# A change to a kernel

A Trainium2 kernel in raw Bass. Each change is traced through the code before it is run; then its result is given, and at the end why.

## The inputs

From the reference program:

~~~python
kernel_name = 'mk_cond_resid_d2_seqx_r2_6278c0'
_drawn_inputs = setup_inputs
def setup_inputs(seed: int=0):
    np.random.seed(seed)
    _w = jnp.asarray
    def _rec_inputs():
        import jax
        import jax.numpy as jnp
        _rk = jax.random.key(seed)
        x = -7.109e-05 + 0.9999 * jax.random.normal(jax.random.fold_in(_rk, 1), (32, 128, 2048), jnp.float32)
        _lenS = 128 - jax.random.randint(jax.random.fold_in(_rk, 7), (32,), 0, max(1, 128 // 4) + 1, jnp.int32)
        _lenS2 = 128 - jax.random.randint(jax.random.fold_in(_rk, 8), (32,), 0, max(1, 128 // 4) + 1, jnp.int32)
        itok_B_0_15 = jax.random.randint(jax.random.fold_in(_rk, 11), (32,), 0, 16, jnp.int32)
        itok_B_3_7 = jax.random.randint(jax.random.fold_in(_rk, 12), (32,), 3, 8, jnp.int32)
        return (x, itok_B_0_15, itok_B_3_7)
    x, itok_B_0_15, itok_B_3_7 = _rec_inputs()
    def _L0_cond_setup():
        import jax, jax.numpy as jnp
        import numpy as np
        B, C, T = (64, 128, 2048)
        S, D = (16, 128)
        key = jax.random.key(seed)
        k1, k2, k3 = jax.random.split(key, 3)
        x = jax.random.normal(k1, (B, C, T), dtype=jnp.float32)
        condition = jax.random.randint(k2, (B,), 0, S, dtype=jnp.int64)
        bound = float(np.sqrt(6.0 / C))
        weights = jax.random.uniform(k3, (S, C, D), dtype=jnp.float32, minval=-bound, maxval=bound)
        return {'x': x, 'condition': condition, 'weights': weights}
    _L0_cond_all = _L0_cond_setup()
    _L0_cond_in = {k: v for k, v in _L0_cond_all.items() if k in ('weights',)}
    del _L0_cond_all
    def _L1_cond_setup():
        import jax, jax.numpy as jnp
        import numpy as np
        MAX_LORAS, OUT, IN = (8, 2048, 2048)
        B, S = (4, 1024)
        key = jax.random.key(seed)
        k1, k2, k3 = jax.random.split(key, 3)
        x = jax.random.normal(k1, (B, S, IN), dtype=jnp.float32)
        weight = jax.random.normal(k2, (MAX_LORAS, OUT, IN), dtype=jnp.float32) * 0.02
        adapter_ids = jax.random.randint(k3, (B,), 0, MAX_LORAS, dtype=jnp.int32)
        return {'x': x, 'weight': weight, 'adapter_ids': adapter_ids}
    _L1_cond_all = _L1_cond_setup()
    _L1_cond_in = {k: v for k, v in _L1_cond_all.items() if k in ('weight',)}
    del _L1_cond_all
    return {'x': x, 'itok_B_0_15': itok_B_0_15, 'itok_B_3_7': itok_B_3_7, 'L0_cond_weights': _L0_cond_in['weights'], 'L1_cond_weight': _L1_cond_in['weight']}
def setup_inputs(seed=0):
    import zlib
    import numpy as np
    out = dict(_drawn_inputs(seed))
    spreads = {}
    factors = {}
    for name, (base, spread) in spreads.items():
        noise = np.random.default_rng([zlib.crc32(name.encode()), seed]).standard_normal(out[name].shape)
        drawn = base * np.exp(spread * noise) if base else spread * noise
        out[name] = jnp.asarray(drawn.astype(out[name].dtype))
    for name, factor in factors.items():
        out[name] = (out[name] * factor).astype(out[name].dtype)
    return out
~~~

## The kernel

This version passes the check below. Lines that stand in the diff are not repeated here, as marked.

~~~python
from contextlib import ExitStack
import concourse.bass as bass
from concourse import mybir
F32 = mybir.dt.float32
F32R = mybir.dt.float32r
I32 = mybir.dt.int32
ALU = mybir.AluOpType
COPY = mybir.ActivationFunctionType.Copy
AX_X = mybir.AxisListType.X
ds = bass.ds
P = 128
B = 32
T = 2048
NC = 512
CHUNKS = T // NC
STEPS = CHUNKS * B
KB = T // P
SQ = 32
QUAD = P // SQ
PIECES = 4
# ... lines 21 to 27 stand in the diff
    ctx = ExitStack()
    with ctx:
        def sb(name, shape, dt=F32):
            return ctx.enter_context(nc.sbuf_tensor(name, shape, dt))
        def ps(name, shape):
            return ctx.enter_context(nc.psum_tensor(name, shape, F32))
        def sem(name):
            return ctx.enter_context(nc.semaphore(name))
        y_dram = nc.dram_tensor("y_scratch", (B, P, T), F32, kind="Internal").ap()
        w_high = sb("w_high", [P, 2 * WBUF], F32R)
        w_low = sb("w_low", [P, 2 * WBUF], F32R)
        w_nat = [sb(f"w_nat{s}", [P, OA * PF]) for s in range(2)]
        w_turn = sb("w_turn", [P, KP * NC])
        y_high = [sb(f"y_high{s}", [P, KB * P], F32R) for s in range(2)]
# ... lines 42 to 73 stand in the diff
        sort_mm = sem("sort_mm")
        group_tables = sem("group_tables")
# ... lines 76 to 85 stand in the diff
        y_high_made = sem("y_high_made")
        y_raw_made = sem("y_raw_made")
        y_split = sem("y_split")
        y_stored = sem("y_stored")
        gemm_done = sem("gemm_done")
# ... lines 91 to 107 stand in the diff
                    sp.wait_ge(w_turned, q * PIECES + m + 1)
                    for b in range(QUAD):
# ... lines 110 to 115 stand in the diff
            nc.gpsimd.iota(chunk_seq.rearrange("p (c b) -> p c b", b=B), [[256, CHUNKS], [1, B]], channel_multiplier=0,
                           allow_small_or_imprecise_dtypes=True).then_inc(consts_made, 1)
            nc.gpsimd.iota(counting, [[1, P]], channel_multiplier=0,
                           allow_small_or_imprecise_dtypes=True).then_inc(consts_made, 1)
            nc.gpsimd.iota(part_i[:], [[0, 1]], channel_multiplier=1).then_inc(consts_made, 1)
            pool.wait_ge(consts_made, 1)
# ... lines 122 to 230 stand in the diff
        def _(dve):
            done = [0]
            def link(instruction):
                done[0] += 1
                instruction.then_inc(sort_step, 1)
                dve.wait_ge(sort_step, done[0])
            dve.sem_inc(w_turned, 2)
            nc.vector.memset(cols[:], 0.0).then_inc(sort_step, 1)
            done[0] = 1
            dve.wait_ge(consts_made, 5)
            nc.vector.tensor_scalar(seq_i[:], part_i[:], B - 1, None, ALU.bitwise_and).then_inc(sort_step, 1)
            nc.vector.tensor_scalar(quad_i[:], part_i[:], P - B, None, ALU.bitwise_and).then_inc(sort_step, 1)
            done[0] += 2
# ... lines 244 to 348 stand in the diff
                blocks = seq[s][:].rearrange("c (m j r) -> c m r j", m=PIECES, r=KP)
                for k in range(KB):
                    last = nc.tensor.matmul(y_ps[:, k * P:(k + 1) * P], blocks[:, k // KP, k % KP, :], a0[s][:],
# ... lines 352 to 359 stand in the diff
                    if k % KP == 0:
                        pe.wait_ge(w_ready, q * PIECES + (k // KP + 1))
                    ys = y_high[s][:, k * P:(k + 1) * P]
                    nc.tensor.matmul(out_ps[s][:], ys, w_high[:, ds(at + k * NC, NC)], start=(k == 0), stop=False)
                    nc.tensor.matmul(out_ps[s][:], ys, w_low[:, ds(at + k * NC, NC)], start=False, stop=False)
                pe.wait_ge(y_split, t + 1)
                for k in range(KB):
                    ys = y_low[s][:, k * P:(k + 1) * P]
                    last = nc.tensor.matmul(out_ps[s][:], ys, w_high[:, ds(at + k * NC, NC)],
# ... lines 369 to 386 stand in the diff
    import concourse.bacc as bacc
    from concourse.bass_utils import run_bass_kernel_spmd
    nc = bacc.Bacc("TRN2", target_bir_lowering=False, num_devices=1, dynamic_dma_scratch_size=1024)
    arrays, args = {}, []
    for name in _INS:
        a = np.ascontiguousarray(inputs[name])
        arrays[f"in_{name}"] = a
        args.append(nc.dram_tensor(f"in_{name}", a.shape, mybir.dt.from_np(a.dtype), kind="ExternalInput").ap())
    args.append(nc.dram_tensor("out", (B, P, T), F32, kind="ExternalOutput").ap())
    build(nc, *args)
    r = run_bass_kernel_spmd(nc, [arrays], core_ids=[0])
    return r.results[0]["out"]
~~~

## The check

Each version is built for the chip and then run in the instruction-level simulator with its race detector on. The run must end, and the outputs must be finite and agree with the reference within bounds. A version can fail by a data race, a semaphore race, a deadlock, NaN or inf, wrong values, a read of memory that it has not written, or a refusal by the build. The simulator fills memory that was never written with NaN and refuses most reads of bytes that still belong to an earlier tile.

## Change 1, to the kernel above

~~~diff
--- before.py
+++ after.py
@@ -21,7 +21,9 @@
 KP = KB // PIECES
 PF = SQ * KP
 OA = NC // SQ
+TURN = 6
 WBUF = KB * NC
+HALF = KP * NC // 2
 MAXQ = 32
 DMA = 16
 def build(nc, x, cond, adapter, w0, w1, out):
@@ -42,32 +44,32 @@
         y_low = [sb(f"y_low{s}", [P, KB * P], F32R) for s in range(2)]
         seq = [sb(f"seq{s}", [P, T]) for s in range(2)]
         y_raw = sb("y_raw", [P, KB * P])
+        ring = [*seq, y_raw]
         a0 = [sb(f"a0_{s}", [P, P]) for s in range(2)]
         out_sb = [sb(f"out_sb{s}", [P, NC]) for s in range(2)]
         ident_zero = sb("ident_zero", [P, (2 * CHUNKS - 1) * P])
         ident = ident_zero[:, (CHUNKS - 1) * P:CHUNKS * P]
         chunk_seq, counting, key_row, not_before, at_step, own, before, before_group, hot = (
             y_raw[:, i * P:(i + 1) * P] for i in range(9))
-        at_group, past_group = hot[:, 0:MAXQ], hot[:, MAXQ:2 * MAXQ]
+        by_group = hot[:, 0:2 * MAXQ]
         part_i = sb("part_i", [P, 1], I32)
         seq_i = sb("seq_i", [P, 1], I32)
         quad_i = sb("quad_i", [P, 1], I32)
         ids_row = sb("ids_row", [P, B], I32)
         cond_i = sb("cond_i", [B, 1], I32)
         cols = sb("cols", [P, 16])
-        COL = {n: i for i, n in enumerate(
-            ["seq", "quad", "cond", "column", "key", "group_key", "rank", "start", "first", "row", "first_row",
-             "first_quad", "group", "group2", "one"])}
-        def col(name):
-            return cols[:, COL[name]:COL[name] + 1]
-        step_tab = sb("step_tab", [1, 3 * STEPS], I32)
-        group_of = sb("group_of", [1, STEPS], I32)
-        buffer_of = sb("buffer_of", [1, STEPS], I32)
-        group_tab = sb("group_tab", [1, 3 * MAXQ + 1], I32)
+        COLS = ["seq", "cond", "result", "group", "first_row", "first_eye", "one",
+                "quad", "key", "group_key", "rank", "start", "first", "row", "eye", "group2"]
+        def col(first, last=None):
+            return cols[:, COLS.index(first):COLS.index(last or first) + 1]
+        SEQ, COND, RESULT, GROUP = range(4)
+        step_tab = sb("step_tab", [4, STEPS], I32)
+        buffer_tab = sb("buffer_tab", [4, STEPS], I32)
+        ROW, EYE, FREE = range(3)
+        group_tab = sb("group_tab", [3, 2 * MAXQ + 2], I32)
         y_ps = ps("y_ps", [P, KB * P])
         out_ps = [ps(f"out_ps{s}", [P, NC]) for s in range(2)]
-        sort_ps = out_ps[1]
-        GROUP_PS, STEP_PS, OF_PS, TAB_PS = 0, 4, 4, 4
+        group_ps, step_ps, group_tab_ps = out_ps[1][:, 0:1], out_ps[1][0:4, P:2 * P], out_ps[1][0:3, 2 * P:2 * P + 2 * MAXQ]
         ids_loaded = sem("ids_loaded")
         consts_made = sem("consts_made")
         sort_step = sem("sort_step")
@@ -76,10 +78,12 @@
         step_tables = sem("step_tables")
         w_loaded = [sem(f"w_loaded{s}") for s in range(2)]
         w_diag = sem("w_diag")
+        w_half_turned = sem("w_half_turned")
         w_turned = sem("w_turned")
         w_rounded = sem("w_rounded")
         w_ready = sem("w_ready")
         seq_loaded = [sem(f"seq_loaded{s}") for s in range(2)]
+        y_loaded = [sem(f"y_loaded{r}") for r in range(3)]
         a_loaded = [sem(f"a_loaded{s}") for s in range(2)]
         a_ready = sem("a_ready")
         y_made = sem("y_made")
@@ -91,17 +95,20 @@
         out_free = sem("out_free")
         out_stored = [sem(f"out_stored{s}") for s in range(2)]
         block = ctx.enter_context(nc.Block())
-        def table(eng, tab, i, most, at=0):
-            return eng.value_load(tab[0:1, ds(i + at, 1)], min_val=0, max_val=most)
+        def by_step(eng, row, t, most, tab=step_tab):
+            return eng.value_load(tab[row:row + 1, ds(t, 1)], min_val=0, max_val=most)
+        def of_group(eng, row, q, most):
+            return eng.value_load(group_tab[row:row + 1, ds(q, 1)], min_val=0, max_val=most)
+        def count_groups(eng):
+            return by_step(eng, GROUP, STEPS - 1, MAXQ - 1) + 1
         @block.sync
         def _(sp):
             sp.dma_start(ids_row[:], adapter.partition_broadcast(P)).then_inc(ids_loaded, DMA)
             sp.dma_start(cond_i[:], cond.rearrange("(b o) -> b o", o=1)).then_inc(ids_loaded, DMA)
-            sp.wait_ge(step_tables, 1)
-            groups = sp.value_load(group_of[0:1, STEPS - 1:STEPS], min_val=3, max_val=MAXQ - 1) + 1
+            sp.wait_ge(group_tables, 1)
             rows = w1.rearrange("e o i -> (e o) i")
-            with sp.Fori(0, groups) as q:
-                row = table(sp, group_tab, q, rows.shape[0] - NC)
+            def load_group(q):
+                row = of_group(sp, ROW, q, rows.shape[0] - NC)
                 chunk = rows[ds(row, NC), :].rearrange("(a p) i -> p a i", p=SQ)
                 for m in range(PIECES):
                     s = m % 2
@@ -110,6 +117,10 @@
                         i0 = (m * QUAD + b) * PF
                         sp.dma_start(w_nat[s][b * SQ:(b + 1) * SQ, :].rearrange("p (a f) -> p a f", f=PF),
                                      chunk[:, :, i0:i0 + PF]).then_inc(w_loaded[s], DMA)
+            load_group(0)
+            sp.wait_ge(step_tables, 1)
+            with sp.Fori(1, count_groups(sp)) as q:
+                load_group(q)
         @block.gpsimd
         def _(pool):
             nc.gpsimd.memset(ident_zero[:], 0.0).then_inc(consts_made, 1)
@@ -122,109 +133,120 @@
             nc.gpsimd.affine_select(out=ident, in_=ident, compare_op=ALU.not_equal, fill=1.0, base=0,
                                     pattern=[[-1, P]], channel_multiplier=1).then_inc(consts_made, 1)
             pool.wait_ge(consts_made, 5)
-            def first_weights(t, s):
-                pool.wait_ge(a_loaded[s], (t - s) * (DMA // 2) + DMA)
+            def first_weights(p, s):
+                pool.wait_ge(a_loaded[s], (p + 1) * DMA)
                 nc.gpsimd.tensor_tensor(a0[s][:], a0[s][:], ident, ALU.add).then_inc(a_ready, 1)
             def low_part(t, s, raw):
                 pool.wait_ge(y_high_made, t + 1)
                 nc.gpsimd.tensor_tensor(y_low[s][:], raw, y_high[s][:], ALU.subtract).then_inc(y_split, 1)
-            def from_y_raw(t, s):
+            def low_part_0(t, s):
                 pool.wait_ge(y_raw_made, t + 1)
                 low_part(t, s, y_raw[:])
             first_weights(0, 0)
-            with pool.Fori(0, B - 2, 2) as t:
-                for s in range(2):
-                    first_weights(t + s + 1, 1 - s)
-                    from_y_raw(t + s, s)
-            first_weights(B - 1, 1)
-            from_y_raw(B - 2, 0)
-            from_y_raw(B - 1, 1)
-            with pool.Fori(B, STEPS - 1, 2) as t:
-                for s in range(2):
-                    low_part(t + s, s, seq[s][:])
+            with pool.Fori(0, B // 2 - 1) as p:
+                first_weights(p, 1)
+                low_part_0(2 * p, 0)
+                first_weights(p + 1, 0)
+                low_part_0(2 * p + 1, 1)
+            first_weights(B // 2 - 1, 1)
+            low_part_0(B - 2, 0)
+            low_part_0(B - 1, 1)
+            with pool.Fori(0, (STEPS - B) // TURN) as k:
+                for d in range(TURN):
+                    low_part(k * TURN + (B + d), d % 2, ring[d % 3][:])
         @block.scalar
         def _(act):
             act.sem_inc(out_free, 2)
-            def load_x(t, s):
-                b = table(act, step_tab, t, B - 1)
-                c = table(act, step_tab, t, w0.shape[0] - 1, STEPS)
+            def load_x(p, s):
+                b = by_step(act, SEQ, 2 * p + s, B - 1)
+                c = by_step(act, COND, 2 * p + s, w0.shape[0] - 1)
                 act.dma_start(seq[s][:], x[ds(b, 1), :, :].rearrange("o c t -> (o c) t")).then_inc(seq_loaded[s], DMA)
                 act.dma_start(a0[s][:], w0[ds(c, 1), :, :].rearrange("o c d -> (o c) d")).then_inc(a_loaded[s], DMA)
-            def load_y(t, s):
-                b = table(act, step_tab, t, B - 1)
-                act.dma_start(seq[s][:], y_dram[ds(b, 1), :, :].rearrange("o p n -> (o p) n")).then_inc(seq_loaded[s], DMA)
-            def high_part(t, s, raw, first=False):
+            def load_y(t, r):
+                b = by_step(act, SEQ, t, B - 1)
+                act.dma_start(ring[r][:], y_dram[ds(b, 1), :, :].rearrange("o p n -> (o p) n")).then_inc(y_loaded[r], DMA)
+            def take_y(t, s, first=False):
+                act.wait_ge(y_made, t + 1)
                 if not first:
                     act.wait_ge(gemm_done, t)
-                nc.scalar.activation(y_high[s][:], raw, COPY).then_inc(y_high_made, 1)
-            def take_y(t, s, first=False):
-                act.wait_ge(y_made, t + 1)
-                high_part(t, s, y_ps[:], first)
+                nc.scalar.activation(y_high[s][:], y_ps[:], COPY).then_inc(y_high_made, 1)
                 if not first:
                     act.wait_ge(y_stored, t * DMA)
                     act.wait_ge(y_split, t)
                 nc.scalar.activation(y_raw[:], y_ps[:], COPY).then_inc(y_raw_made, 1)
-                b = table(act, step_tab, t, B - 1)
+                b = by_step(act, SEQ, t, B - 1)
                 act.wait_ge(y_raw_made, t + 1)
                 act.dma_start(y_dram[ds(b, 1), :, :].rearrange("o p n -> (o p) n"), y_raw[:]).then_inc(y_stored, DMA)
-            def take_result(t, s, first=False):
-                b = table(act, step_tab, t, B - 1)
-                n0 = table(act, step_tab, t, T - NC, 2 * STEPS)
+            def take_result(p, s, first=False):
+                t = 2 * p + s
+                at = by_step(act, RESULT, t, B * P * T - NC)
                 if not first:
-                    act.wait_ge(out_stored[s], (t - s) * (DMA // 2))
+                    act.wait_ge(out_stored[s], p * DMA)
                 act.wait_ge(gemm_done, t + 2)
                 nc.scalar.activation(out_sb[s][:], out_ps[s][:], COPY).then_inc(out_free, 1)
                 act.wait_ge(out_free, t + 3)
-                act.dma_start(out[ds(b, 1), :, ds(n0, NC)].rearrange("o d n -> (o d) n"), out_sb[s][:])\
-                   .then_inc(out_stored[s], DMA)
-            def step_0(t, s, first=False):
-                act.wait_ge(y_made, t + 2)
-                load_x(t + 3, 1 - s)
-                take_y(t + 1, 1 - s)
-                take_result(t, s, first)
-            def step_n(t, s, load=True):
-                act.wait_ge(seq_loaded[1 - s], (t + s) * (DMA // 2) + DMA)
-                high_part(t + 1, 1 - s, seq[1 - s][:])
-                if load:
-                    act.wait_ge(y_split, t + 2)
-                    load_y(t + 3, 1 - s)
-                take_result(t, s)
+                act.dma_start(bass.AP(out.tensor, at, [[T, P], [1, NC]]), out_sb[s][:]).then_inc(out_stored[s], DMA)
             act.wait_ge(step_tables, 1)
             load_x(0, 0)
+            act.wait_ge(w_loaded[0], QUAD * DMA)
+            load_x(0, 1)
+            for m in range(PIECES):
+                for h in range(2):
+                    if h == 0:
+                        act.wait_ge(w_half_turned, m + 1)
+                    else:
+                        act.wait_ge(w_turned, m + 3)
+                    at = m * KP * NC + h * HALF
+                    nc.scalar.activation(w_high[:, at:at + HALF], w_turn[:, h * HALF:(h + 1) * HALF], COPY)\
+                        .then_inc(w_rounded, 1)
+                if m == 0:
+                    act.wait_ge(y_made, 1)
+                    load_x(1, 0)
+                    take_y(0, 0, first=True)
+            act.wait_ge(y_made, 2)
             load_x(1, 1)
-            act.wait_ge(y_made, 1)
+            take_y(1, 1)
+            take_result(0, 0, first=True)
+            act.wait_ge(y_made, 3)
             load_x(2, 0)
-            take_y(0, 0, first=True)
-            step_0(0, 0, first=True)
-            step_0(1, 1, first=True)
-            with act.Fori(2, B - 4, 2) as t:
-                step_0(t, 0)
-                step_0(t + 1, 1)
-            step_0(B - 4, 0)
+            take_y(2, 0)
+            take_result(0, 1, first=True)
+            with act.Fori(1, B // 2 - 2) as p:
+                act.wait_ge(y_made, 2 * p + 2)
+                load_x(p + 1, 1)
+                take_y(2 * p + 1, 1)
+                take_result(p, 0)
+                act.wait_ge(y_made, 2 * p + 3)
+                load_x(p + 2, 0)
+                take_y(2 * p + 2, 0)
+                take_result(p, 1)
+            p = B // 2 - 2
+            act.wait_ge(y_made, B - 2)
+            load_x(p + 1, 1)
+            take_y(B - 3, 1)
+            take_result(p, 0)
             for t in (B - 3, B - 2):
                 act.wait_ge(y_made, t + 2)
-                load_y(t + 3, 1 - t % 2)
-                take_y(t + 1, 1 - t % 2)
-                take_result(t, t % 2)
+                load_y(t + 3, (t + 3) % B)
+                take_y(t + 1, (t + 1) % 2)
+                take_result(t // 2, t % 2)
             act.wait_ge(y_stored, B * DMA)
-            with act.Fori(B - 1, STEPS - 4, 2) as t:
-                act_t = t
-                act.wait_ge(seq_loaded[0], (act_t + 1) * (DMA // 2) + DMA)
-                high_part(act_t + 1, 0, seq[0][:])
-                act.wait_ge(y_split, act_t + 2)
-                load_y(act_t + 3, 0)
-                take_result(act_t, 1)
-                act_t = t + 1
-                act.wait_ge(seq_loaded[1], (act_t) * (DMA // 2) + DMA)
-                high_part(act_t + 1, 1, seq[1][:])
-                act.wait_ge(y_split, act_t + 2)
-                load_y(act_t + 3, 1)
-                take_result(act_t, 0)
-            for t in (STEPS - 3, STEPS - 2):
-                act.wait_ge(seq_loaded[1 - t % 2], (t + 1) // 2 * DMA + DMA)
-                high_part(t + 1, 1 - t % 2, seq[1 - t % 2][:])
-                take_result(t, t % 2)
-            take_result(STEPS - 1, 1)
+            def later_step(k, d, load=True):
+                t = k * TURN + (B + d)
+                act.wait_ge(y_loaded[d % 3], (k * (TURN // 3) + (d // 3 + 1)) * DMA)
+                act.wait_ge(gemm_done, t)
+                nc.scalar.activation(y_high[d % 2][:], ring[d % 3][:], COPY).then_inc(y_high_made, 1)
+                if load:
+                    act.wait_ge(y_split, t)
+                    load_y(t + 2, (d + 2) % 3)
+                take_result(k * (TURN // 2) + (B + d - 1) // 2, (d + 1) % 2)
+            turns = (STEPS - B) // TURN
+            with act.Fori(0, turns - 1) as k:
+                for d in range(TURN):
+                    later_step(k, d)
+            for d in range(TURN):
+                later_step(turns - 1, d, load=d < TURN - 2)
+            take_result(STEPS // 2 - 1, 1)
             for s in range(2):
                 act.wait_ge(out_stored[s], STEPS // 2 * DMA)
         @block.vector
@@ -244,105 +266,116 @@
             dve.wait_ge(sort_step, done[0])
             nc.vector.tensor_copy(col("seq"), seq_i[:]).then_inc(sort_step, 1)
             nc.vector.tensor_copy(col("quad"), quad_i[:]).then_inc(sort_step, 1)
-            nc.vector.tensor_scalar(col("column"), quad_i[:], NC // B, None, ALU.mult).then_inc(sort_step, 1)
+            nc.vector.tensor_scalar(col("eye"), quad_i[:], -float(P // B), float((CHUNKS - 1) * P), ALU.mult,
+                                    ALU.add).then_inc(sort_step, 1)
+            nc.vector.tensor_scalar(col("result"), quad_i[:], float(NC // B), None, ALU.mult).then_inc(sort_step, 1)
             nc.vector.memset(col("one"), 1.0).then_inc(sort_step, 1)
-            done[0] += 4
+            done[0] += 5
+            dve.wait_ge(sort_step, done[0])
+            link(nc.vector.scalar_tensor_tensor(out=col("result"), in0=col("seq"), scalar=float(P * T),
+                                                in1=col("result"), op0=ALU.mult, op1=ALU.add))
             dve.wait_ge(ids_loaded, 2 * DMA)
             link(nc.vector.scalar_tensor_tensor(
                 out=key_row.rearrange("p (c b) -> p c b", b=B),
                 in0=ids_row[:].unsqueeze(1).to_broadcast([P, CHUNKS, B]), scalar=float(B),
                 in1=chunk_seq.rearrange("p (c b) -> p c b", b=B), op0=ALU.mult, op1=ALU.add))
-            nc.vector.tensor_copy(col("cond")[0:B, :], cond_i[:]).then_inc(sort_step, 1)
-            done[0] += 1
             link(nc.vector.tensor_tensor(own, key_row, ident, ALU.mult))
             link(nc.vector.reduce_sum(col("key"), own, AX_X))
-            link(nc.vector.tensor_tensor(col("group_key"), col("key"), col("seq"), ALU.subtract))
             nc.vector.tensor_scalar(before, key_row, col("key"), None, ALU.is_lt).then_inc(sort_step, 1)
+            nc.vector.tensor_tensor(col("group_key"), col("key"), col("seq"), ALU.subtract).then_inc(sort_step, 1)
+            nc.vector.tensor_scalar(not_before, key_row, col("key"), None, ALU.is_ge).then_inc(sort_step, 1)
+            done[0] += 3
+            dve.wait_ge(sort_step, done[0])
             nc.vector.tensor_scalar(before_group, key_row, col("group_key"), None, ALU.is_lt).then_inc(sort_step, 1)
+            nc.vector.reduce_sum(col("rank"), before, AX_X).then_inc(sort_step, 1)
             done[0] += 2
-            link(nc.vector.tensor_scalar(not_before, key_row, col("key"), None, ALU.is_ge))
-            nc.vector.reduce_sum(col("rank"), before, AX_X).then_inc(sort_step, 1)
-            done[0] += 1
+            dve.wait_ge(sort_step, done[0])
             link(nc.vector.reduce_sum(col("start"), before_group, AX_X))
-            nc.vector.tensor_tensor(col("first"), col("rank"), col("start"), ALU.is_equal).then_inc(sort_step, 1)
-            done[0] += 1
-            link(nc.vector.tensor_scalar(at_step, counting, col("rank"), None, ALU.is_equal))
-            assert done[0] == SORTED
-            link(nc.vector.tensor_scalar(col("row"), col("quad"), float(NC // B - T // B * 256 // B), None, ALU.mult))
+            link(nc.vector.tensor_tensor(col("first"), col("rank"), col("start"), ALU.is_equal))
+            assert done[0] == RANKED
+            nc.vector.tensor_scalar(at_step, counting, col("rank"), None, ALU.is_equal).then_inc(sort_step, 1)
+            nc.vector.tensor_copy(col("cond")[0:B, :], cond_i[:]).then_inc(sort_step, 1)
+            nc.vector.tensor_scalar(col("row"), col("quad"), -float(T // B * 256 // B - NC // B), None,
+                                    ALU.mult).then_inc(sort_step, 1)
+            nc.vector.tensor_tensor(col("first_eye"), col("eye"), col("first"), ALU.mult).then_inc(sort_step, 1)
+            done[0] += 4
+            dve.wait_ge(sort_step, done[0])
             link(nc.vector.scalar_tensor_tensor(out=col("row"), in0=col("group_key"), scalar=float(T // B),
                                                 in1=col("row"), op0=ALU.mult, op1=ALU.add))
             nc.vector.tensor_tensor(col("first_row"), col("row"), col("first"), ALU.mult).then_inc(sort_step, 1)
-            nc.vector.tensor_tensor(col("first_quad"), col("quad"), col("first"), ALU.mult).then_inc(sort_step, 1)
-            done[0] += 2
             dve.wait_ge(sort_mm, 1)
-            nc.vector.tensor_scalar(col("group"), sort_ps[:, 0:1], -1.0, None, ALU.add).then_inc(sort_step, 1)
-            done[0] += 1
-            link(nc.vector.tensor_scalar(col("group2"), sort_ps[:, 0:1], 1.0, None, ALU.add))
-            nc.vector.tensor_scalar(at_group, counting[:, 0:MAXQ], col("group"), None, ALU.is_equal).then_inc(sort_step, 1)
-            nc.vector.tensor_scalar(past_group, counting[:, 0:MAXQ], col("group2"), None, ALU.is_ge).then_inc(sort_step, 1)
+            nc.vector.tensor_scalar(col("group"), group_ps, -1.0, None, ALU.add).then_inc(sort_step, 1)
+            nc.vector.tensor_scalar(col("group2"), group_ps, 1.0, None, ALU.add).then_inc(sort_step, 1)
+            done[0] += 3
+            dve.wait_ge(sort_step, done[0])
+            nc.vector.tensor_scalar(by_group[:, 0:MAXQ], counting[:, 0:MAXQ], col("group"), None,
+                                    ALU.is_equal).then_inc(sort_step, 1)
+            nc.vector.tensor_scalar(by_group[:, MAXQ:], counting[:, 0:MAXQ], col("group2"), None,
+                                    ALU.is_ge).then_inc(sort_step, 1)
             done[0] += 2
             assert done[0] == GROUPED
             dve.wait_ge(sort_mm, 2)
-            o = 4
-            link(nc.vector.tensor_copy(group_of[:], sort_ps[0:1, o:o + STEPS]))
-            o += STEPS
-            nc.vector.tensor_copy(group_tab[:, 0:MAXQ], sort_ps[0:1, o:o + MAXQ]).then_inc(sort_step, 1)
-            nc.vector.tensor_scalar(group_tab[:, MAXQ:2 * MAXQ], sort_ps[0:1, o + MAXQ:o + 2 * MAXQ], -float(P // SQ),
-                                    float((CHUNKS - 1) * P), ALU.mult, ALU.add).then_inc(sort_step, 1)
-            nc.vector.tensor_scalar(group_tab[:, 2 * MAXQ:3 * MAXQ], sort_ps[0:1, o + 2 * MAXQ:o + 3 * MAXQ], 1.0, None,
-                                    ALU.add).then_inc(sort_step, 1)
-            nc.vector.tensor_scalar(buffer_of[:], group_of[:], 1, WBUF.bit_length() - 1, ALU.bitwise_and,
-                                    ALU.logical_shift_left).then_inc(sort_step, 1)
-            nc.vector.tensor_copy(step_tab[:], y_ps[0:1, 0:3 * STEPS]).then_inc(sort_step, 1)
-            done[0] += 5
-            dve.wait_ge(sort_step, done[0])
-            dve.sem_inc(step_tables, 1)
-            groups = dve.value_load(group_of[0:1, STEPS - 1:STEPS], min_val=3, max_val=MAXQ - 1) + 1
-            with dve.Fori(0, groups, 2) as q2:
-                eyes = [table(dve, group_tab, q2 + buf, (CHUNKS - 1) * P, MAXQ) for buf in range(2)]
-                frees = [dve.value_load(group_tab[0:1, ds(q2 + buf + 2 * MAXQ, 1)], min_val=1, max_val=STEPS + 1)
-                         for buf in range(2)]
+            nc.vector.tensor_copy(group_tab[:, 0:2 * MAXQ], group_tab_ps).then_inc(group_tables, 1)
+            dve.wait_ge(sort_mm, 3)
+            link(nc.vector.tensor_copy(step_tab[:], step_ps))
+            nc.vector.tensor_scalar(buffer_tab[:], step_tab[:], 1, WBUF.bit_length() - 1, ALU.bitwise_and,
+                                    ALU.logical_shift_left).then_inc(step_tables, 1)
+            def add_identity(q, m, eye):
+                s = m % 2
+                dve.wait_ge(w_loaded[s], (q * 2 + m // 2 + 1) * (QUAD * DMA))
+                squares = bass.AP(w_nat[s], 0, [[OA * PF, P], [KP * PF, QUAD], [PF + SQ, KP], [1, SQ]])
+                one = ident_zero[:, ds(eye + m * P, P)]
+                one = one.rearrange("p (b c) -> p b c", c=SQ).unsqueeze(2).to_broadcast([P, QUAD, KP, SQ])
+                nc.vector.tensor_tensor(squares, squares, one, ALU.add).then_inc(w_diag, 1)
+                dve.wait_ge(w_diag, q * PIECES + m + 1)
+            def turn(m, r0, r1):
+                nat = w_nat[m % 2][:].rearrange("p (a c r) -> p r a c", r=KP, c=SQ)
+                turned = w_turn[:].rearrange("p (r a c) -> p r a c", r=KP, c=SQ)
+                return nc.vector.transpose(turned[:, r0:r1], nat[:, r0:r1])
+            eye = of_group(dve, EYE, 0, (CHUNKS - 1) * P)
+            for m in range(PIECES):
+                add_identity(0, m, eye)
+                turn(m, 0, KP // 2).then_inc(w_half_turned, 1)
+                turn(m, KP // 2, KP).then_inc(w_turned, 1)
+                for h in range(2):
+                    at = m * KP * NC + h * HALF
+                    dve.wait_ge(w_rounded, 2 * m + h + 1)
+                    last = nc.vector.tensor_tensor(w_low[:, at:at + HALF], w_turn[:, h * HALF:(h + 1) * HALF],
+                                                   w_high[:, at:at + HALF], ALU.subtract)
+                last.then_inc(w_ready, 1)
+                dve.wait_ge(w_ready, m + 1)
+            def prepare(q, buf, eye):
+                for m in range(PIECES):
+                    n = q * PIECES + m
+                    at = buf * WBUF + m * KP * NC
+                    high = w_high[:, at:at + KP * NC]
+                    low = w_low[:, at:at + KP * NC]
+                    add_identity(q, m, eye)
+                    turn(m, 0, KP).then_inc(w_turned, 1)
+                    dve.wait_ge(w_turned, n + 3)
+                    nc.vector.tensor_copy(high, w_turn[:]).then_inc(w_rounded, 1)
+                    dve.wait_ge(w_rounded, n + PIECES + 1)
+                    nc.vector.tensor_tensor(low, w_turn[:], high, ALU.subtract).then_inc(w_ready, 1)
+                    dve.wait_ge(w_ready, n + 1)
+            prepare(1, 1, of_group(dve, EYE, 1, (CHUNKS - 1) * P))
+            with dve.Fori(2, count_groups(dve), 2) as q:
+                eyes = [of_group(dve, EYE, q + buf, (CHUNKS - 1) * P) for buf in range(2)]
+                frees = [of_group(dve, FREE, q + (MAXQ + buf), STEPS) for buf in range(2)]
                 for buf in range(2):
-                    q, eye = q2 + buf, eyes[buf]
-                    dve.wait_ge(gemm_done, frees[buf])
-                    for m in range(PIECES):
-                        s = m % 2
-                        n = q * PIECES + m
-                        nat = w_nat[s][:].rearrange("p (a c r) -> p r a c", r=KP, c=SQ)
-                        turned = w_turn[:].rearrange("p (r a c) -> p r a c", r=KP, c=SQ)
-                        at = buf * WBUF + m * KP * NC
-                        high = w_high[:, at:at + KP * NC]
-                        low = w_low[:, at:at + KP * NC]
-                        dve.wait_ge(w_loaded[s], (q * 2 + m // 2 + 1) * (QUAD * DMA))
-                        squares = bass.AP(w_nat[s], 0, [[OA * PF, P], [KP * PF, QUAD], [PF + SQ, KP], [1, SQ]])
-                        one = ident_zero[:, ds(eye + m * P, P)]
-                        one = one.rearrange("p (b c) -> p b c", c=SQ).unsqueeze(2).to_broadcast([P, QUAD, KP, SQ])
-                        nc.vector.tensor_tensor(squares, squares, one, ALU.add).then_inc(w_diag, 1)
-                        dve.wait_ge(w_diag, n + 1)
-                        nc.vector.transpose(turned, nat).then_inc(w_turned, 1)
-                        dve.wait_ge(w_turned, n + 3)
-                        nc.vector.tensor_copy(high, w_turn[:]).then_inc(w_rounded, 1)
-                        dve.wait_ge(w_rounded, n + 1)
-                        nc.vector.tensor_tensor(low, w_turn[:], high, ALU.subtract).then_inc(w_ready, 1)
-                        dve.wait_ge(w_ready, n + 1)
+                    dve.wait_ge(gemm_done, frees[buf] + 1)
+                    prepare(q + buf, buf, eyes[buf])
         @block.tensor
         def _(pe):
             pe.sem_inc(gemm_done, 1)
-            pe.wait_ge(sort_step, SORTED)
-            nc.tensor.matmul(sort_ps[:, 0:1], not_before, col("first"), start=True, stop=True).then_inc(sort_mm, 1)
-            for i, name in enumerate(["seq", "cond", "column"]):
-                nc.tensor.matmul(y_ps[0:1, i * STEPS:(i + 1) * STEPS], col(name), at_step, start=True, stop=True)
+            pe.wait_ge(sort_step, RANKED)
+            nc.tensor.matmul(group_ps, not_before, col("first"), start=True, stop=True).then_inc(sort_mm, 1)
             pe.wait_ge(sort_step, GROUPED)
-            o = 4
-            nc.tensor.matmul(sort_ps[0:1, o:o + STEPS], col("group"), at_step, start=True, stop=True)
-            o += STEPS
-            for name, taken in (("first_row", at_group), ("first_quad", at_group), ("one", past_group)):
-                last = nc.tensor.matmul(sort_ps[0:1, o:o + MAXQ], col(name), taken, start=True, stop=True)
-                o += MAXQ
-            last.then_inc(sort_mm, 1)
+            nc.tensor.matmul(group_tab_ps, col("first_row", "one"), by_group, start=True, stop=True).then_inc(sort_mm, 1)
+            nc.tensor.matmul(step_ps, col("seq", "group"), at_step, start=True, stop=True).then_inc(sort_mm, 1)
             pe.wait_ge(step_tables, 1)
-            def first_layer(t, s, first=False):
-                pe.wait_ge(seq_loaded[s], (t - s) * (DMA // 2) + DMA)
+            def first_layer(p, s, first=False):
+                t = 2 * p + s
+                pe.wait_ge(seq_loaded[s], (p + 1) * DMA)
                 pe.wait_ge(a_ready, t + 1)
                 if not first:
                     pe.wait_ge(y_raw_made, t)
@@ -352,8 +385,8 @@
                                             start=True, stop=True)
                 last.then_inc(y_made, 1)
             def gemm(t, s):
-                q = table(pe, group_of, t, MAXQ - 1)
-                at = table(pe, buffer_of, t, WBUF)
+                q = by_step(pe, GROUP, t, MAXQ - 1)
+                at = by_step(pe, GROUP, t, WBUF, buffer_tab)
                 pe.wait_ge(y_high_made, t + 1)
                 pe.wait_ge(out_free, t + 1)
                 for k in range(KB):
@@ -369,18 +402,19 @@
                                             start=False, stop=(k == KB - 1))
                 last.then_inc(gemm_done, 1)
             first_layer(0, 0, first=True)
-            with pe.Fori(0, B - 2, 2) as t:
-                for s in range(2):
-                    first_layer(t + s + 1, 1 - s)
-                    gemm(t + s, s)
-            first_layer(B - 1, 1)
+            with pe.Fori(0, B // 2 - 1) as p:
+                first_layer(p, 1)
+                gemm(2 * p, 0)
+                first_layer(p + 1, 0)
+                gemm(2 * p + 1, 1)
+            first_layer(B // 2 - 1, 1)
             gemm(B - 2, 0)
             gemm(B - 1, 1)
-            with pe.Fori(B, STEPS - 1, 2) as t:
-                for s in range(2):
-                    gemm(t + s, s)
-SORTED = 19
-GROUPED = 27
+            with pe.Fori(B // 2, STEPS // 2) as p:
+                gemm(2 * p, 0)
+                gemm(2 * p + 1, 1)
+RANKED = 19
+GROUPED = 29
 _INS = ["x", "itok_B_0_15", "itok_B_3_7", "L0_cond_weights", "L1_cond_weight"]
 def kernel(**inputs):
     import numpy as np
~~~

### Trace

1. Hunks in order.
- Constants: `TURN = 6`, `HALF = KP * NC // 2` = 1024.
- Buffers: `ring = [seq0, seq1, y_raw]`, `by_group`, reordered `COLS`, `step_tab` and `buffer_tab` [4,128], `group_tab` [3,66]; `group_ps`, `step_ps`, `group_tab_ps` all in the bank of `out_ps[1]`.
- Semaphores: `w_half_turned`, `y_loaded[0..2]`.
- Helpers read table row `row` at partition `row`; sync loads group 0 after `group_tables`, then `Fori(1, count_groups)`.
- Sync hunk: `load_group(0)` peeled.
- Pool: pair-indexed loops, ring reads. Scalar: `w_high` halves for group 0, ring loads, flat output AP.
- Vector: sort rewritten, groups 0 and 1 peeled, `Fori(2, count_groups, 2)`.
- Tensor: three sort matmuls, `gemm` tables, pair loops, `RANKED = 19`, `GROUPED = 29`.

2. `sort_step` count: 1, +2 = 3, +5 = 8, result link 9, `key_row` 10, `own` 11, `key` 12, +3 = 15, +2 = 17, `start` 18, `first` 19 = RANKED. Then +4 = 23, row link 24, +3 = 27, +2 = 29 = GROUPED. Both asserts hold. Could a wait be met by the wrong increments? Value 19 comes from the linked `first` instruction alone, and 29 needs every increment.

3. Same-engine reads on vector. `result` is awaited at 8; `group_key` at 15 before `before_group`; `eye` at 8; `row` at 23 and 24; `group`, `group2` at 27. `step_tab` is linked before `buffer_tab` reads it. Each read-after-write has its wait.

4. PSUM bank of `out_ps[1]`. The tensor engine issues:
`matmul(group_tab_ps, ...).then_inc(sort_mm, 1)` (value 2), then at once `matmul(step_ps, col("seq", "group"), at_step, ...).then_inc(sort_mm, 1)` (value 3), with no wait between.
Vector does `dve.wait_ge(sort_mm, 2)` and then `tensor_copy(group_tab[:, 0:2 * MAXQ], group_tab_ps)`.
`group_tab_ps` is partitions 0:3, columns 256:320; `step_ps` is partitions 0:4, columns 128:256. `out_ps[1]` is [128,512] fp32, one 2 KiB bank; both regions lie in quadrant 0.
Does anything order the vector read against the third matmul? The copy waits only for 2. The third matmul waits for nothing past `sort_step` 29, and the copy increments `group_tables`, on which the tensor engine never waits. The Trainium skill, page "PSUM — Partial Sum Buffer", states that two engines on one bank and quadrant collide even at disjoint columns, and that guarding must go by bank. The removed code put the only increment to 2 on the last matmul of the block (`last.then_inc(sort_mm, 1)`), so the reader started after all writes. That ordering is gone: an unordered tensor write and vector read in one bank and quadrant.

5. Other users of that bank. The reads of `group_ps` follow `sort_mm` 1 and finish before GROUPED, which the second matmul awaits. `start=True` clears bits only, so `group_tab_ps` data survives. `gemm(1, 1)` comes after `pe.wait_ge(step_tables, 1)`, raised by the `buffer_tab` instruction behind the linked `step_ps` copy.

6. Table contents. `col("first_row", "one")` is columns 4:7, output [3,64]: ROW and EYE use columns 0:32 (group match), FREE uses row 2, columns 32:64. `col("seq", "group")` gives rows SEQ, COND, RESULT, GROUP. `cond` is zero beyond partition 32 by the memset and is only used for steps below 32. `eye` = 384 − 4·quad, in 0..384. `result` = seq·262144 + quad·16, at most 31·262144 + 1536, exact in fp32. `row` factor −(512 − 16) equals the old 16 − 512. `value_load` from partitions 1 to 3 is new; the Trainium skill does not say whether it is refused.

7. Vector's read of `group_tab`: `eye = of_group(dve, EYE, 0, ...)` follows the copy without a wait on `group_tables`. The skill's VectorE page, "DVE Perf Modes", says an intervening vector op removed stale reads in measurement; the link on the `step_tab` copy lies between. `buffer_tab` is read by the tensor engine only, after `step_tables`. Vector's `count_groups` reads the linked `step_tab`. Columns 64, 65 of `group_tab` are never written; `q + MAXQ + buf` reaches 64 only with q ≥ 31, while ids 3..7 give at most 5·4 = 20 groups.

8. Group loop. Groups number 4 × distinct adapters, so even; `Fori(2, 20, 2)` covers 2..19. Sync's wait `w_turned ≥ q*4+m+1` with preset 2 frees `w_nat[s]` after turn n−2. `w_turned` rises once per piece, in group 0 on the second half. `w_rounded`: scalar gives 8 for group 0; for n = 4 the wait is n + 5 = 9, matching the ninth. Scalar waits `w_half_turned ≥ m+1` and `w_turned ≥ m+3`; vector overwrites `w_turn` only after `w_ready ≥ m+1`, whose instruction follows `w_rounded ≥ 2m+2`. The h = 0 subtract reads `w_turn` after `w_rounded`, which follows the turn through scalar.

9. Deadlock in the prologue? After m = 0 scalar waits `y_made ≥ 1`, which needs `load_x(0, 0)` and `a_ready` 1 only. `take_y(0, 0)` then lets `first_layer(0, 1)` run; `gemm(0)` waits `w_ready` 1..4, which vector raises behind scalar's halves. `act.wait_ge(w_loaded[0], 64)`: the next loads into that semaphore wait for `w_turned ≥ 3`, so 64 means piece 0. No cycle.

10. `y_raw` holds the sort scratch; the first `take_y` write follows `step_tables`, after all matmuls reading it. Scalar loop: p = 1..13 takes y 3..28, results 2..27, loads up to step 30; the tail loads step 31 after `y_made ≥ 30`, takes y 29, result 28. t = 29: `load_y(32, 0)` after `y_made ≥ 31` (step 30 done with `seq0`); t = 30: `load_y(33, 1)` after `y_made ≥ 32`. Their `y_dram` rows: step 32 reads the same sequence as step 0, stored long before under `y_stored` waits.

11. Ring. 96/6 = 16 turns. k = 0, d = 0: t = 32, slot 0, wait 16; `y_split ≥ 32` and `y_stored ≥ 512` free `y_raw` for `load_y(34, 2)`. d = 1: `y_split ≥ 33` frees slot 0 for step 35; scalar's read of it is covered through `y_high_made`. d = 3 waits 32 on slot 0. k = 7, d = 4: t = 78, slot 1, wait (14+2)·16, the 16th load there. Last: d = 3 loads step 127 into slot 2, read at d = 5 with (30+2)·16. Pool uses the same slots and t. `take_result(3k + (31+d)//2, (d+1)%2)` is step t−1: d = 0 gives 31, d = 1 gives 32. Parities agree, since 32 and 6 are even.

12. Weighing. Counts, ring and tables close. The one open fault is step 4: the vector copy out of `group_tab_ps` and the `step_ps` matmul share a bank and quadrant with no ordering, during the sort, before any main work. A build refusal of the partition-offset `value_load` is possible but unsupported by printed lines. The forecast is a PSUM bank conflict reported as a data race.

Verdict before the run: it fails with a data race (chance of passing: 30 in 100).

### Result

The version failed with a data race.

~~~text
PsumBankConflict: PSUM bank conflict (core 0): DVE READ(out_ps1) and the earlier PE WRITE(out_ps1) both use PSUM bank 5, partitions 0-31, and nothing orders them: the earlier instruction is PE instruction #3 and engine DVE is only synchronized with PE instructions through #2.
Prior Instruction I-1981 :  PE Matmult out=[dt.float32@out_ps1_set+128:[[512, 4], [1, 128]]] in=[dt.float32@y_raw_set+512:[[2048, 128], [1, 128]], dt.float32@cols_set:[[16, 128], [1, 4]]] start_tensor_calc=True stop_tensor_calc=True tile_size=(128, 32) tile_position=(0, 0)  update:S[sort_mm]++1
Current Instruction I-1573 : DVE TensorCopy wait:S[sort_mm]>=2 out=[dt.int32@group_tab_set:[[66, 3], [1, 64]]] in=[dt.float32@out_ps1_set+256:[[512, 3], [1, 64]]]  update:S[group_tables]++1
~~~

## Trying a fix

Step 4 found this. The message's PE instruction #3 is the `step_ps` matmul raising `sort_mm` to 3; the DVE TensorCopy reads `group_tab_ps` after `sort_mm>=2`, hence synchronization only through #2. Both use `out_ps1`, bank 5. Moving `step_ps` into `y_ps` keeps the early group table.

~~~diff
--- before.py
+++ after.py
@@ -70,5 +70,5 @@
         y_ps = ps("y_ps", [P, KB * P])
         out_ps = [ps(f"out_ps{s}", [P, NC]) for s in range(2)]
-        group_ps, step_ps, group_tab_ps = out_ps[1][:, 0:1], out_ps[1][0:4, P:2 * P], out_ps[1][0:3, 2 * P:2 * P + 2 * MAXQ]
+        group_ps, step_ps, group_tab_ps = out_ps[1][:, 0:1], y_ps[0:4, 0:STEPS], out_ps[1][0:3, 2 * P:2 * P + 2 * MAXQ]
         ids_loaded = sem("ids_loaded")
         consts_made = sem("consts_made")
~~~

`y_ps` has its own banks and is idle during the sort, so matmul #3 no longer meets the copy. `first_layer` overwrites it only after `step_tables`, which follows the linked `step_ps` copy. No space or count changes. The remaining risk is a second fault: the `group_tab` loads lean on the later `sort_step` wait, and the new group and ring loops have not yet run. Passing is somewhat more likely than not. Chance of passing: 68 in 100.

The patched version passed the check.

The patched version passed, so `y_ps` takes `step_ps` without a conflict; it was not run on a chip. The patch cures the fault: the matmul that raises `sort_mm` to 3 now writes another bank. It gives up no overlap, since `first_layer` already waited for `step_tables`. The pass also ran the group and ring loops, but no run tested those hunks alone.

## Why change 1 failed

The rule comes from the Trainium skill, page "PSUM — Partial Sum Buffer": two engines must not touch one bank and 32-partition quadrant at once, even at disjoint columns. Before the change, `last.then_inc(sort_mm, 1)` sat on the final sort matmul, so the count that the reader awaited covered every write.

A chip would be harmed if the two overlap (not run): the skill page reports a `PSUM_COLLISION` error and wrong read data, here the values of `group_tab`.

The trace in hindsight. Step 4 decided it, with the same pair and missing wait that the message names.

The patched version keeps the `value_load` from partitions 1 to 3, so the build accepts it. That settles the doubt of steps 6 and 12. It also keeps the `group_tab` read of step 7, and the simulator accepted that. Step 7 stretched a measurement about vector ops to a `value_load`, which remains not run on a chip. Step 8's `Fori(2, 20, 2)` assumed all five adapter ids occur; its evenness argument does not depend on that.

To carry over. When one semaphore increment after a block of matmuls is split so that a reader starts earlier, check that no later matmul writes the PSUM bank and quadrant being read unless it is ordered after that read. Disjoint columns give no protection.
